# A change to a kernel

A Trainium2 kernel in raw Bass for eight cores. Each change is traced through the code before it is run; then its result is given, and at the end why.

## The inputs

From the reference program:

~~~python
kernel_name = 'mk_macaron_d1_jaxref_4096_70c49c'
~~~

The reference program's inputs, by name, type and shape, before any split over the cores:

~~~text
L0_attn_x: float32 [2, 4096, 4096]
L0_attn_Wq: float32 [4096, 4096]
L0_attn_Wk: float32 [128, 4096]
L0_attn_Wv: float32 [128, 4096]
L0_attn_Wo: float32 [4096, 4096]
L0_ffn_W_base: float32 [4096, 4096]
L0_ffn_b_base: float32 [4096]
L0_ffn_W_router: float32 [8, 4096]
L0_ffn_A: float32 [8, 16, 4096]
L0_ffn_B: float32 [8, 4096, 16]
~~~

## The kernel

This version passes the check below. Parts that the changes do not touch are left out, as marked.

~~~python
import numpy as np
import concourse.bass as bass
import concourse.mybir as mybir
from concourse.bass_utils import run_bass_kernel_spmd
from contextlib import ExitStack
F32 = mybir.dt.float32
BF16 = mybir.dt.bfloat16
AX = mybir.AxisListType
ALU = mybir.AluOpType
ACT = mybir.ActivationFunctionType
D = 4096
NC = 32
H = 32
DH = 128
OWN = 1024
EXT = 1536
NKC = EXT // 128
# ... lines 18 to 20 left out
PE, ACE, DVE, POOL, SP = "tensor", "scalar", "vector", "gpsimd", "sync"
ENGS = (SP, POOL, ACE, DVE, PE)
class Prog:
    def __init__(self):
        self.ops = {e: [] for e in ENGS}
        self.cnt = {e: 0 for e in ENGS}
    def emit(self, e, fn, waits=(), inc=True):
        self.ops[e].append((fn, tuple(t for t in waits if t is not None), e if inc else None, 1))
        if inc:
            self.cnt[e] += 1
        return (e, self.cnt[e])
    def dma(self, e, sem, out, in_, waits=()):
        self.cnt.setdefault(sem, 0)
        self.cnt[sem] += 16
        self.ops[e].append((lambda q, o=out, i=in_: q.dma_start(out=o, in_=i),
                            tuple(t for t in waits if t is not None), sem, 16))
        return (sem, self.cnt[sem])
    def drain(self, e=DVE):
        self.ops[e].append((lambda v: v.drain(), (), None, 0))
    def now(self, e):
        return (e, self.cnt[e]) if self.cnt[e] else None
def resh(ap, shape):
    names = [chr(97 + i) for i in range(len(shape))]
    return ap.rearrange("p (" + " ".join(names) + ") -> p " + " ".join(names),
                        **{n: s for n, s in zip(names, shape)})
class Region:
    def __init__(self, t, off, words):
        self.t, self.off, self.end = t, off, off + words
    def f32(self, words, shape=None):
        o = self.off
        self.off += words
        assert self.off <= self.end, (self.off, self.end)
        ap = self.t[:, o:o + words]
        return resh(ap, shape) if shape else ap
    def bf16(self, n, shape=None):
        ap = self.f32((n + 1) // 2).bitcast(BF16)
        return resh(ap, shape) if shape else ap
# ... lines 58 to 62 left out
    def again(self):
        return Region(self.t, self.off, self.end - self.off)
def build():
    nc = bass.Bass("TRN2", target_bir_lowering=False, dynamic_dma_scratch_size=2048)
    dt = lambda n, s, d=F32, k="ExternalInput": nc.dram_tensor(n, s, d, kind=k).ap()
    xp_h = dt("xp", [12, 128, NC * 128])
    xr_h = dt("xr", [3, NC, 128, 512])
    wb_h = dt("wb", [NC, 128, D])
    wq_h = dt("wq", [NC, 128, D])
# ... lines 72 to 75 left out
    wr_h = dt("wr", [128, NC * 8])
    bs_h = dt("bs", [128, D])
    bb_h = dt("bb", [128, NC])
    cos_h = dt("cosx", [3, 128, 512])
    sin_h = dt("sinx", [3, 128, 512])
    a01_h = dt("a01", [128, 16])
    vm_h = dt("vm", [128, NKC])
    eye_h = dt("eye", [128, 128])
    out_h = dt("out", [2, NC, 128, 512], F32, "ExternalOutput")
    x1h = dt("x1h", [3, NC, 128, 512], F32, "Internal")
    x2h = dt("x2h", [2, NC, 128, 512], F32, "Internal")
    ctx = ExitStack()
    E = ctx.enter_context
    arena = E(nc.sbuf_tensor("arena", [128, AW], F32))
    PS = E(nc.psum_tensor("PS", [128, 4096], F32))
    bank = lambda b: PS[:, b * 512:(b + 1) * 512]
    bankh = lambda b: PS[:, b * 512:(b + 1) * 512].bitcast(BF16)
    pr = Prog()
    root = Region(arena, 0, AW)
    cst = root.sub(1488)
    XCR = [root.sub(8192) for _ in range(3)]
# ... lines 97 to 100 left out
    xc = [r.again().bf16(NC * 512, (NC, 512)) for r in XCR]
# ... lines 102 to 104 left out
    idb = cst.bf16(128)
    onesb = cst.bf16(128)
    onesf = cst.f32(128)
    one1 = cst.f32(1)
    eps1 = cst.f32(1)
    eps4 = cst.f32(1)
    bh = cst.f32(NC)
    vmf = cst.f32(NKC)
    vmb = cst.bf16(NKC)
    a01 = cst.f32(16)
    eyef = cst.f32(128)
    rst = cst.f32(NC * 8)
    ltm = cst.f32(32, (4, 8))
    eq1 = cst.f32(32, (4, 8))
    eq2 = cst.f32(32, (4, 8))
    msk = cst.f32(32, (4, 8))
    m1 = cst.f32(4)
    m2 = cst.f32(4)
    dm = cst.f32(4)
    p1 = cst.f32(4)
    p2 = cst.f32(4)
    rcol = cst.f32(4)
    hwt = cst.bf16(512)
    msb = [cst.f32(128) for _ in range(2)]
    o1 = OR.again()
# ... lines 130 to 143 stand in the diff
    f1["rh"] = rhr.again().f32(1536)
    tabh = [rhr.f32(512) for _ in range(2)]
# ... lines 146 to 152 stand in the diff
    OT = OR.again().bf16(2 * H * 512, (2, H, 512))
    ring2 = [OR.again().f32(8192)[:, k * 512:(k + 1) * 512] for k in range(16)]
    x1r = XCR[1].again()
    f2 = dict(ar=x1r.bf16(NC * 136, (NC, 136)), bb=x1r.bf16(D),
              xs=[x1r.f32(512) for _ in range(4)], tmp=[x1r.f32(512) for _ in range(2)],
              hw=x1r.bf16(OWN))
    kv2 = KVR.again()
    f2.update(acc1=kv2.f32(1024), acc2=kv2.f32(1024), sqs=[kv2.f32(512) for _ in range(2)],
              rh=kv2.f32(1024))
    kvr = KVR.again()
    krb = kvr.bf16(EXT)
    vext = kvr.bf16(NKC * 130, (NKC, 130))
    tab = [[kvr.f32(512) for _ in range(2)] for _ in range(2)]
    att = XCR[2].again()
    sgb = [att.bf16(3072) for _ in range(2)]
# ... lines 168 to 192 stand in the diff
    def load_half(src, dst, tile=None, hf=0):
        k = stg_n[0] % 2
        stg_n[0] += 1
        assert all(q[0] != k for q in stg_q)
        stg_q.append((k, pr.dma(SP, "stg%d" % k, stg[k], src, [stg_free[k]]), dst, tile, hf))
    def cast_half(extra=None, parts=1):
        k, g, dst, tile, hf = stg_q.pop(0)
        ws = [g, extra]
        if tile is not None and tile >= 3 and hf == 0:
            free = wt_done[tile - 3].get("end")
            assert free is not None, tile
            ws.append(free)
        s3 = resh(stg[k], (16, 128))
# ... lines 206 to 210 left out
        stg_free[k] = c
        if tile is not None:
            wt_done[tile]["tok"][hf] = c
        return c
    def stage(src, dst, extra=None, parts=1):
        load_half(src, dst)
        return cast_half(extra, parts)
    wt_n = [0]
    wt_done = {}
    def wload(src, half=None, k=None):
        if half in (None, 0):
            k = wt_n[0]
            wt_n[0] += 1
            wt_done[k] = {"tok": [None, None]}
        w = wring[k % 3]
        for hf in ((0, 1) if half is None else (half,)):
            load_half(src[:, hf * 2048:(hf + 1) * 2048], w[:, hf * 16:(hf + 1) * 16, :], k, hf)
        return k
# ... lines 229 to 231 left out
    def wtile(src, parts=1, half=None, k=None):
        k = wload(src, half, k)
        for _ in ((0, 1) if half is None else (half,)):
            cast_half(None, parts)
        return k
    g_n = [0]
    bank_free = {}
    def kpart(wk, rhs_t, rdy=(), stop=False, chunks=range(NC), g=None, per=None):
        w = wring[wk % 3]
        tk = wt_done[wk]["tok"]
        if g is None:
            g = g_n[0]
            g_n[0] += 1
        b = g % 4
        tok = None
        for n, c in enumerate(chunks):
            ws = []
            if n == 0:
                ws = [tk[0], bank_free.get(b)] + list(rdy)
            if c == 16:
                ws = ws + [tk[1]]
            fin = (n == len(chunks) - 1)
            tok = pr.emit(PE, lambda t, c=c, b=b, w=w, n=n, fin=fin, r=rhs_t: t.matmul(
                bank(b), w[:, c, :], r[:, c, :], start=(n == 0), stop=(fin and stop)), ws, fin)
            if per is not None:
                per(n)
        return g, tok
    ar_free = [None, None]
    def aphase_piece(f, xct, p, rdy, lo=None):
        b = 4 + p // 2
        o = (p % 2) * 256
        tok = None
        for c in range(NC):
            ws = list(rdy) + [ar_free[p // 2]] if c == 0 else []
            tok = pr.emit(PE, lambda t, c=c, b=b, o=o, p=p: t.matmul(
                bank(b)[:, o:o + 136], xct[:, c, p * 128:(p + 1) * 128], f["ar"][:, c, :],
                start=(c == 0), stop=(c == NC - 1)), ws, c == NC - 1)
        return tok
    gt = {"d": None, "a": None, "pe": None}
    def rcolumn(f, t, r_tok, b6_free):
        rh = f["rh"][:, t * 512:(t + 1) * 512]
        tok = None
        for p in range(4):
            tok = pr.emit(PE, lambda q, p=p: q.matmul(
                bank(6)[:, p:p + 1], rh[0:1, p * 128:(p + 1) * 128], one1[0:1, 0:1],
                start=True, stop=True), [r_tok, b6_free, c_set] if p == 0 else [], p == 3)
        return pr.emit(ACE, lambda a: a.activation(rcol, bank(6)[:, 0:4], ACT.Copy), [tok, gt["d"]])
    def gating(f, t, a_tok, rc):
        arv = resh(PS[:, 4 * 512:6 * 512], (4, 256))
        pr.emit(DVE, lambda v: v.tensor_copy(ltm, arv[:, :, 128:136]), [a_tok])
        pr.drain()
        pr.emit(DVE, lambda v: v.reduce_max(m1, ltm, axis=AX.X))
        pr.drain()
        b8 = lambda x: x.unsqueeze(2).broadcast_to([128, 4, 8])
        pr.emit(DVE, lambda v: v.tensor_tensor(eq1, ltm, b8(m1), ALU.is_equal))
        pr.drain()
        pr.emit(DVE, lambda v: v.scalar_tensor_tensor(msk, eq1, -1e30, ltm, ALU.mult, ALU.add))
        pr.drain()
        pr.emit(DVE, lambda v: v.reduce_max(m2, msk, axis=AX.X))
        pr.drain()
        pr.emit(DVE, lambda v: v.tensor_tensor(eq2, msk, b8(m2), ALU.is_equal))
        pr.emit(DVE, lambda v: v.tensor_tensor(dm, m1, m2, ALU.subtract))
# ... lines 294 to 300 stand in the diff
        pr.emit(DVE, lambda v: v.tensor_tensor(eq1, eq1, eq2, ALU.add))
        pr.drain()
        h4 = resh(hwt, (4, 8, 16))
        tok = None
        for p in range(4):
            tok = pr.emit(DVE, lambda v, p=p: v.tensor_tensor(
                h4[:, p], resh(arv[:, p, 0:128], (8, 16)),
                eq1[:, p, :].unsqueeze(2).broadcast_to([128, 8, 16]), ALU.mult), [gt["pe"]] if p == 0 else [])
        gt["d"] = tok
        return tok
    def gtrans(f, t, tok):
        tp = None
        for p in range(4):
            tp = pr.emit(PE, lambda q, p=p: q.transpose(
                bankh(4)[:, p * 128:(p + 1) * 128], hwt[:, p * 128:(p + 1) * 128], idb),
                [tok] if p == 0 else [], p == 3)
        gt["pe"] = tp
        hw = pr.emit(ACE, lambda a: a.activation(
            f["hw"][:, t * 512:(t + 1) * 512], bankh(4)[:, 0:512], ACT.Copy), [tp])
        ar_free[0], ar_free[1] = hw, tok
        return hw
    def bpart(f, of, t, g, hw_tok):
        return pr.emit(PE, lambda q, b=g % 4: q.matmul(
            bank(b), f["bb"][:, of * 128:(of + 1) * 128], f["hw"][:, t * 512:(t + 1) * 512],
            start=False, stop=True), [hw_tok])
# ... lines 326 to 328 left out
    st_tok = {}
    def load_xs(f, n, src, extra=()):
# ... lines 331 to 335 left out
    def evac(f, kind, of, t, g, mm, dst, stat=True):
# ... lines 337 to 342 left out
        if kind == "ffn":
            pr.emit(DVE, lambda v: v.tensor_tensor(
                bank(b), bank(b), f["rh"][:, t * 512:(t + 1) * 512], ALU.mult), [mm, xs_ld[n]])
            pr.drain()
            ev = pr.emit(DVE, lambda v: v.scalar_tensor_tensor(
                xs, bank(b), bh[:, of:of + 1], xs, ALU.add, ALU.add))
        else:
            ev = pr.emit(DVE, lambda v: v.tensor_tensor(xs, bank(b), xs, ALU.add), [mm, xs_ld[n]])
        bank_free[b] = ev
        st = pr.dma(POOL, "st%d" % k, dst, xs, [ev])
        st_tok[(kind, of, t)] = st
        free = [st]
        s = f["sqs"][j]
        if stat == "late":
            sb = s.bitcast(BF16)
            pr.emit(ACE, lambda a: a.activation(sb[:, 0:512], xs, ACT.Copy), [ev, sqs_free[j]])
            sq = pr.emit(ACE, lambda a: a.activation(sb[:, 512:1024], xs, ACT.Square))
            late.setdefault((kind, t), []).append((sb, sq, j))
            free.append(sq)
        elif stat:
            a1 = f["acc1"][:, t * 512:(t + 1) * 512]
            a2 = f["acc2"][:, t * 512:(t + 1) * 512]
            sq = pr.emit(ACE, lambda a: a.activation(s, xs, ACT.Square), [ev, sqs_free[j]])
# ... lines 366 to 373 left out
    def stat_mm(f, kind, t, n, bm_, bs_, ws=()):
        if n == 0:
            for src, b in ((f["acc1"], bm_), (f["acc2"], bs_)):
                pr.emit(PE, lambda q, b=b, s_=src[:, t * 512:(t + 1) * 512]: q.matmul(
                    bank(b), onesf, s_, start=True, stop=False), [acc_tok[(kind, t)]] + list(ws), False)
        sb, sq, j = late[(kind, t)][n]
        pr.emit(PE, lambda q: q.matmul(bank(bm_), onesb, sb[:, 0:512], start=False, stop=(n == 2)), [sq], False)
        tok = pr.emit(PE, lambda q: q.matmul(bank(bs_), onesb, sb[:, 512:1024], start=False, stop=(n == 2)))
        sqs_free[j] = tok
        return tok
    def stat_end(f, t, bm_, bs_, tok):
        a1 = f["acc1"][:, t * 512:(t + 1) * 512]
        a2 = f["acc2"][:, t * 512:(t + 1) * 512]
        pr.emit(ACE, lambda a: a.activation(a1, bank(bm_), ACT.Copy), [tok])
        m = pr.emit(ACE, lambda a: a.activation(a2, bank(bm_), ACT.Square))
        v = pr.emit(DVE, lambda v: v.tensor_tensor(a2, bank(bs_), a2, ALU.subtract), [m])
# ... lines 390 to 499 stand in the diff
    pos = {ot: n for n, ot in enumerate(order)}
    def f1_load(n):
# ... lines 502 to 512 stand in the diff
        of, t, g = pend.pop(0)
        mm = bpart(f1, of, t, g, hw_tok[t] if of < 3 else None)
# ... lines 515 to 547 stand in the diff
        rg_ld[key] = pr.dma(SP, "rg%s" % slot_key, slot, src[t, c:c + 2].rearrange("c p n -> p c n"),
                            [rg_free.get(slot_key)] + list(waits))
    def pair_center(f, key, t, c, slot, slot_key, dst, bm_, m_tok, pe_tok, eng):
        o = dst[:, c:c + 2, :]
        if eng == DVE:
            mean = bank(bm_)
        else:
            mean = f["acc1"][:, t * 512:(t + 1) * 512]
        rg_free[slot_key] = pr.emit(eng, lambda v: v.tensor_tensor(
            o, slot, mean.unsqueeze(1).broadcast_to([128, 2, 512]), ALU.subtract),
            [rg_ld[key], m_tok, pe_tok])
        return rg_free[slot_key]
# ... lines 560 to 567 stand in the diff
            if n >= len(x1_seq):
# ... lines 569 to 575 stand in the diff
    ctr2 = {}
# ... lines 577 to 582 stand in the diff
            t, c = x1_seq[n]
            sk, sl = x1_slot(n)
# ... lines 585 to 603 stand in the diff
    stat_ws = [b6_free[0], b7_free[0], ar_free[0], ar_free[1]]
    def f1_late(t, n, ws=()):
        return stat_mm(f1, "ffn", t, n, MB[t][0], MB[t][1], ws)
    def f1_last(of, t, per=None):
        g, tok = kpart(W[of], xc[t], (), per=per)
        mm = bpart(f1, of, t, g, None)
        return g, tok, mm
    def f1_lev(of, t, g, mm):
        evac(f1, "ffn", of, t, g, mm, x1h[t, of], "late")
        f1_load(pos[(of, t)] + 4)
    def stat_done(t, tok):
        bm[t], bv[t] = stat_end(f1, t, MB[t][0], MB[t][1], tok)
    box = {}
    def at(c0, fn):
        def per(c):
            if c == c0:
                box["tok"] = fn()
        return per
    wcast()
    Wk = wload(wk_h)
    g, tok, mm = f1_last(29, 2)
    f1_lev(29, 2, g, mm)
    g, tok, mm = f1_last(30, 2, at(18, lambda: f1_late(2, 0, stat_ws)))
    f1_lev(30, 2, g, mm)
    g, tok, mm = f1_last(31, 2, at(18, lambda: f1_late(2, 1)))
    f1_lev(31, 2, g, mm)
    xdone[2] = tok
    g, tok, mm = f1_last(29, 0, at(18, lambda: f1_late(2, 2)))
    stat_done(2, box["tok"])
# ... lines 633 to 675 stand in the diff
        pr.emit(DVE, lambda v: v.tensor_tensor(dst[0], cs[0], a2, ALU.mult), [ld, evac_end, r2_tok[t]])
        cs_free[j] = tab_tok[t] = pr.emit(DVE, lambda v: v.tensor_tensor(dst[1], cs[1], a2, ALU.mult))
        pr.drain()
        return dst
    st_all = [st_tok[("ffn", 31, t)] for t in range(3)] + [st_tok[("ffn", 30, 1)], st_tok[("ffn", 29, 1)]]
    def rope(src, tb, dst, t1, t2, eng, ws, wadd=()):
        pr.emit(DVE, lambda v: v.tensor_tensor(t1, src, tb[0], ALU.mult), ws)
        pr.emit(DVE, lambda v: v.tensor_tensor(t2[0:64], src[64:128], tb[1][0:64], ALU.mult))
        e = pr.emit(DVE, lambda v: v.tensor_tensor(t2[64:128], src[0:64], tb[1][64:128], ALU.mult))
        if eng == DVE:
            pr.drain()
        return e, pr.emit(eng, lambda v: v.tensor_tensor(dst, t1, t2, ALU.add), [e] + list(wadd))
# ... lines 688 to 690 left out
    def kv_mm(t, which, per=None):
        w = wring[(Wk if which == 0 else Wv) % 3]
        tk = wt_done[Wk if which == 0 else Wv]["tok"]
        b = kv_bank[t][which]
        tok = None
        for c in range(NC):
            ws = [ctr2[(t, c)]]
            if c == 0:
                ws += [tk[0], bank_free.get(b) if b < 4 else bv[(1, 0)[b - 4]], kv_free.get(b)]
            if c == 16:
                ws += [tk[1]]
            tok = pr.emit(PE, lambda q, c=c: q.matmul(
                bank(b), w[:, c, :], xc[t][:, c, :], start=(c == 0), stop=(c == NC - 1)), ws, c == NC - 1)
            if per is not None:
                per(c)
        kv_pe[(t, which)] = tok
# ... lines 707 to 713 stand in the diff
    vtp = {}
    b7v = [None]
    def v_evac(t):
        b = kv_bank[t][1]
        j = t % 2
        kv_free[b] = pr.emit(DVE, lambda v: v.tensor_tensor(
            vTb[j], bank(b), f1["acc2"][:, t * 512:(t + 1) * 512], ALU.mult),
            [kv_pe[(t, 1)], late_end, vtp.get(j)])
    def v_trans(t):
        b = kv_bank[t][1]
        j = t % 2
        tp = None
        for p in range(4):
            tp = pr.emit(PE, lambda q, p=p: q.transpose(
                bankh(7)[:, p * 128:(p + 1) * 128], vTb[j][:, p * 128:(p + 1) * 128], idb),
                [kv_free[b], ctr0_end, b7v[0]] if p == 0 else [], p == 3)
        vtp[j] = tp
        sl = slice(t * 4, t * 4 + 4)
        pr.emit(DVE, lambda v: v.tensor_tensor(
            vext[:, sl, 0:128], resh(bankh(7)[:, 0:512], (4, 128)),
# ... lines 734 to 766 stand in the diff
    q_ev = {}
    q_rb = {}
    sc_ev = {}
    u_pe = {}
    cmb = {}
    tp_pe = {}
    o_ev = {}
    sb_n = [0]
    sb_free = {}
    av_end = {}
    kv_done = []
    def q_mm(u, per=None):
        h, hf = u // 2, u % 2
        w = wring[WQ[h] % 3]
        tk = wt_done[WQ[h]]["tok"]
        b = u % 2
        tok = None
# ... lines 784 to 811 left out
    def score(u, k):
        hf = u % 2
# ... lines 814 to 816 left out
        tok = None
# ... lines 818 to 829 left out
    def av(u, p):
        hf = u % 2
        b = 5 + p % 2
        base = 2 * (p // 2)
        tok = None
        for i in range(6):
            j = base + i
            sl = ext_slot(4 * hf + j)
            o = s_col(j, p)
            ws = []
            if i == 0:
                ws = [sc_ev[(u, 5)], cmb.get((u, p - 2)) if p >= 2 else cmb.get((u - 1, p + 2))] + kv_done
            tok = pr.emit(PE, lambda q, i=i, sl=sl, o=o: q.matmul(
                bank(b)[:, (i // 2) * 130:(i // 2) * 130 + 130], sgb[u % 2][:, o:o + 128],
                vext[:, sl, :], start=(i % 2 == 0), stop=(i % 2 == 1)), ws, i == 5)
# ... lines 845 to 874 stand in the diff
        for p in range(4):
            tp = pr.emit(PE, lambda q, p=p: q.transpose(
                bankh(7)[:, p * 128:(p + 1) * 128], obf[(u % 2) * 4 + p], idb),
                [cmb[(u, 3)], o_ev.get(u - 1), b7v[0]] if p == 0 else [], p == 3)
        tp_pe[u] = tp
        o_ev[u] = pr.emit(ACE, lambda a: a.activation(OT[:, hf, h, :], bankh(7)[:, 0:512], ACT.Copy),
                          [tp] + o_ws)
    o_ws = []
    def slot(u, filler):
        if u < NU:
# ... lines 885 to 903 stand in the diff
        filler(per)
    SC_AT = [13, 15, 18, 23, 26, 29]
    q_mm(0)
    kv_mm(1, 0)
    wt_done[Wk]["end"] = kv_pe[(1, 0)]
    wcast()
    kv_mm(1, 1)
    wt_done[Wv]["end"] = kv_pe[(1, 1)]
    v_trans(0)
# ... lines 913 to 917 left out
    kv_done = [(DVE, max(v for _, v in kv_done))]
# ... lines 919 to 922 left out
    def wo_k(of, t, rdy=(), per=None, chunks=range(NC), g=None):
        return kpart(WT[of], OT[:, t], rdy, stop=True, chunks=chunks, g=g, per=per)
    for u in range(NU):
        h, hf = u // 2, u % 2
# ... lines 927 to 932 left out
        slot(u, lambda per, u=u: q_mm(u + 1, per))
# ... lines 934 to 958 left out
    pr.ops[POOL].append((lambda q: q.drain(), (z,), None, 0))
# ... lines 960 to 982 left out
        g, mm = wo_k(of, t, [sb_free[2], sb_free[3]] if g_n[0] < 4 else [])
# ... lines 984 to 1006 left out
    def x2_load(k):
        for _ in range(k):
# ... lines 1009 to 1012 left out
            sk, sl = x2_slot(n)
# ... lines 1014 to 1016 left out
    def x2_center(k):
        for _ in range(k):
            n = x2_done[0]
            t, c = x2_seq[n]
            sk, sl = x2_slot(n)
# ... lines 1022 to 1029 left out
            ctr3[(t, c)] = ctr3[(t, c + 1)] = rg_free["x%d" % sk] = pr.emit(
                eng, lambda v, o=o, sl=sl, mean=mean: v.tensor_tensor(
# ... lines 1032 to 1036 left out
    def f2_late(t, n, ws=()):
# ... lines 1038 to 1040 left out
    for of in range(1, 29):
# ... lines 1042 to 1054 left out
        tok = None
# ... lines 1056 to 1081 left out
    def wo_last(of, t, per=None):
        g, mm = wo_k(of, t, (), per=per)
# ... lines 1084 to 1087 left out
    g, mm = wo_last(29, 0)
    wo_lev(29, 0, g, mm)
    g, mm = wo_last(30, 0, at(18, lambda: f2_late(0, 0, b2_ws)))
    wo_lev(30, 0, g, mm)
    g, mm = wo_last(31, 0, at(18, lambda: f2_late(0, 1)))
# ... lines 1093 to 1095 left out
    g, mm = wo_last(29, 1, at(18, lambda: f2_late(0, 2)))
# ... lines 1097 to 1102 left out
    g, mm = wo_last(30, 1, at(18, lambda: f2_late(1, 0, b2_ws)))
# ... lines 1104 to 1108 left out
    g, mm = wo_last(31, 1, at(18, lambda: f2_late(1, 1)))
# ... lines 1110 to 1117 left out
    def rchain2(t):
        rh = f2["rh"][:, t * 512:(t + 1) * 512]
        a2 = f2["acc2"][:, t * 512:(t + 1) * 512]
        ln = pr.emit(ACE, lambda a: a.activation(rh, a2, ACT.Ln, bias=eps4, scale=4.0), [bv2[t]])
# ... lines 1122 to 1134 left out
    def f2_k(of, t, chase=False, per=None):
        g, tok = None, None
# ... lines 1137 to 1154 left out
        pend2.append((of, t, g))
        return tok
    def f2_b():
        of, t, g = pend2.pop(0)
        mm = bpart(f2, of, t, g, hw2[t] if of < 3 else None)
        evac(f2, "ffn", of, t, g, mm, out_h[t, of], stat=False)
        f2_load(fpos[(of, t)] + 4)
        return mm
    f2_k(0, 0, True, at(18, lambda: f2_late(1, 2)))
    stat2_done(1, box["tok"])
    r0 = rchain2(0)
    x2_center(3)
    ar_free[0], ar_free[1] = bv2[0], bv2[1]
    for p in range(4):
        at_ = aphase_piece(f2, xc3[0], p, [ar2_tok])
# ... lines 1170 to 1176 stand in the diff
    r1 = rchain2(1)
    x2_center(7)
    wt_done[WF[0]]["end"] = f2_k(0, 1, True)
    wcast()
    WF[4] = wload(wb_h[4])
    for _ in range(3):
        f2_b()
# ... lines 1184 to 1190 stand in the diff
    wt_done[WF[2]]["end"] = f2_k(2, 1)
    hw2[1] = gtrans(f2, 1, g2)
    f2_k(3, 0)
    pend2.insert(0, pend2.pop())
    for _ in range(4):
        f2_b()
    for of in range(3, 32):
        if of > 3:
            if of + 2 < 32:
                wcast()
            if of + 3 < 32:
                WF[of + 3] = wload(wb_h[of + 3])
# ... lines 1203 to 1213 left out
    with nc.Block() as block:
        def mk(e):
            def run(eng):
                seen = {}
                for fn, waits, sem, by in pr.ops[e]:
                    for (we, wv) in waits:
# ... lines 1220 to 1225 left out
                    if sem is not None:
# ... lines 1227 to 1249 left out
def kernel(L0_attn_x, L0_attn_Wq, L0_attn_Wk, L0_attn_Wv, L0_attn_Wo,
           L0_ffn_W_base, L0_ffn_b_base, L0_ffn_W_router, L0_ffn_A, L0_ffn_B):
    x = np.asarray(L0_attn_x, np.float32)
    B, S, _ = x.shape
    f = lambda a: np.asarray(a, np.float32)
    wr = f(L0_ffn_W_router)
    shared = dict(
# ... lines 1257 to 1264 left out
        bb=np.ascontiguousarray(f(L0_ffn_b_base).reshape(NC, 128).T),
# ... lines 1266 to 1270 left out
    for c in range(8):
# ... lines 1272 to 1295 left out
        m.update(
            xp=np.ascontiguousarray(xs.reshape(12, 128, NC, 128).transpose(0, 3, 2, 1)).reshape(12, 128, NC * 128),
# ... lines 1298 to 1300 left out
            a01=np.ascontiguousarray(np.stack([a0, a1], axis=2).reshape(128, 16)),
# ... lines 1302 to 1312 left out
~~~

## The check

Each version is built for the chip and then run in the instruction-level simulator with its race detector on. The run must end, and the outputs must be finite and agree with the reference within bounds. A version can fail by a data race, a semaphore race, a deadlock, NaN or inf, wrong values, a read of memory that it has not written, or a refusal by the build. The simulator fills memory that was never written with NaN and refuses most reads of bytes that still belong to an earlier tile.

## Change 1, to the kernel above

~~~diff
--- before.py
+++ after.py
@@ -130,14 +130,16 @@
     ring_r = o1.sub(4736)
     ring4 = [ring_r.again().f32(4096)[:, k * 1024:(k + 1) * 1024] for k in range(4)]
     ring4 += [KVR.again().f32(4096)[:, k * 1024:(k + 1) * 1024] for k in range(4)]
+    ring4 += [None] * 4 + [XCR[2].again().f32(8192)[:, k * 1024:(k + 1) * 1024] for k in range(8)]
     f_ar = ring_r.bf16(NC * 136, (NC, 136))
-    f_sq = ring_r.bf16(NC * 128, (NC, 128))
-    f_hs = ring_r.f32(512)
+    f_dg = ring_r.f32(512)
+    f_vc = ring_r.f32(4)
     f1 = dict(ar=f_ar,
               acc1=o1.f32(1536), acc2=o1.f32(1536))
     bbr = o1.sub(2048)
     f1["bb"] = bbr.again().bf16(D)
-    csr = [bbr.f32(512) for _ in range(4)]
+    kt = [bbr.f32(512) for _ in range(2)]
+    csb = [bbr.f32(512) for _ in range(2)]
     hwr = o1.sub(768)
     f1["hw"] = hwr.bf16(EXT)
     rhr = o1.sub(1536)
@@ -146,7 +148,7 @@
     xsr = o1.sub(2048)
     f1["xs"] = [xsr.f32(512) for _ in range(4)]
     tmr = o1.sub(1024)
-    f1["tmp"] = [tmr.f32(512) for _ in range(2)]
+    csr = [tmr.f32(512) for _ in range(2)] + csb
     sqr = o1.sub(1024)
     f1["sqs"] = [sqr.again().f32(1024)[:, k * 512:(k + 1) * 512] for k in range(2)]
     vTb = [sqr.bf16(512) for _ in range(2)]
@@ -168,25 +170,16 @@
     rt1 = [att.f32(512) for _ in range(2)]
     rt2 = [att.f32(512) for _ in range(2)]
     qrb = [att.bf16(512) for _ in range(2)]
-    utm = [att.f32(128) for _ in range(4)]
+    utm = [att.f32(128) for _ in range(8)]
     obf = [att.bf16(128) for _ in range(8)]
-    usm = [att.f32(8) for _ in range(2)]
+    usm = [att.f32(16) for _ in range(2)]
     x2v = XCR[2].again().f32(8192)
     xbuf = [KVR.again().f32(4096), x2v[:, 0:4096], x2v[:, 4096:8192], SGR.again().f32(4096)]
-    pr.dma(SP, "cst", eyef, eye_h)
-    pr.dma(SP, "cst", bh, bb_h)
-    pr.dma(SP, "cst", vmf, vm_h)
-    pr.dma(SP, "cst", a01, a01_h)
-    c_cst = pr.dma(SP, "cst", rst, wr_h)
     pr.emit(DVE, lambda v: v.memset(onesb, 1.0 / D))
     pr.emit(DVE, lambda v: v.memset(onesf, 1.0 / D))
     pr.emit(DVE, lambda v: v.memset(one1, 1.0))
     pr.emit(DVE, lambda v: v.memset(eps1, EPS))
     c_set = pr.emit(DVE, lambda v: v.memset(eps4, 4.0 * EPS))
-    pr.emit(DVE, lambda v: v.tensor_copy(idb, eyef), [c_cst])
-    pr.emit(DVE, lambda v: v.tensor_copy(vmb, vmf))
-    pr.drain()
-    c_con = pr.emit(DVE, lambda v: v.tensor_scalar(bh, bh, 0.5, None, ALU.mult))
     stg_free = [None, None]
     stg_n = [0]
     stg_q = []
@@ -294,7 +287,10 @@
         pr.drain()
         d = pr.emit(DVE, lambda v: v.tensor_tensor(dm, dm, rcol, ALU.mult), [rc])
         pr.emit(ACE, lambda a: a.activation(p1, dm, ACT.Sigmoid, scale=2.0), [d])
-        s = pr.emit(ACE, lambda a: a.activation(p2, dm, ACT.Sigmoid, scale=-2.0))
+        return pr.emit(ACE, lambda a: a.activation(p2, dm, ACT.Sigmoid, scale=-2.0))
+    def gated(f, t, s):
+        arv = resh(PS[:, 4 * 512:6 * 512], (4, 256))
+        b8 = lambda x: x.unsqueeze(2).broadcast_to([128, 4, 8])
         pr.emit(DVE, lambda v: v.scalar_tensor_tensor(eq1, eq1, 2.0, b8(p1), ALU.mult, ALU.mult), [s])
         pr.emit(DVE, lambda v: v.scalar_tensor_tensor(eq2, eq2, 2.0, b8(p2), ALU.mult, ALU.mult))
         pr.drain()
@@ -390,110 +386,123 @@
         return m, v
     xp_ld = {}
     xb_free = [None] * 4
-    A0 = {}
-    def xslot(i):
-        return i % 3 if i < 8 else (0, 3)[i % 2]
+    SLOT = (0, 1, 2, 0, 1, 2, 0, 1, 0, 3, 0, 3)
     def load_piece(i):
-        k = xslot(i)
-        ex = [xb_free[k]]
-        if k == 3:
-            ex += [stg_free[0], stg_free[1]]
-        xp_ld[i] = pr.dma(SP, "xp%d" % k, xbuf[k], xp_h[i], ex)
-    hs_free = [None]
+        k = SLOT[i]
+        for hf in range(2):
+            ex = [stg_free[hf]] if k == 3 else [xb_free[k]]
+            xp_ld[(i, hf)] = pr.dma(SP, "xp%d%s" % (k, "ab"[hf]), xbuf[k][:, hf * 2048:(hf + 1) * 2048],
+                                    xp_h[i][:, hf * 2048:(hf + 1) * 2048], ex)
     msb_free = [None, None]
     b6_free = [None]
     b7_free = [None]
-    sq_free = [None]
+    cast_tok = {}
     mean_tok = {}
     ctr_tok = {}
-    var_tok = {}
     ap_tok = {}
+    def xsl(i, hf=None):
+        t, p = i // 4, i % 4
+        cs = slice(0, NC) if hf is None else slice(hf * 16, hf * 16 + 16)
+        return xc[t][:, cs, p * 128:(p + 1) * 128]
+    def piece_cast(i):
+        k = SLOT[i]
+        for hf in range(2):
+            x = resh(xbuf[k], (NC, 128))[:, hf * 16:hf * 16 + 16, :]
+            cast_tok[(i, hf)] = pr.emit(ACE, lambda a, x=x, hf=hf: a.activation(xsl(i, hf), x, ACT.Copy),
+                                        [xp_ld[(i, hf)]] + ([xb_free[1], xb_free[2]] if i == 8 else []))
     def piece_mean(i):
-        x = xbuf[xslot(i)]
-        pr.emit(POOL, lambda q: q.tensor_tensor(f_hs, x[:, 0:512], x[:, 512:1024], ALU.add),
-                [xp_ld[i], hs_free[0]])
-        tok = pr.now(POOL)
-        for k in range(2, 8):
-            tok = pr.emit(POOL, lambda q, k=k: q.tensor_tensor(
-                f_hs, f_hs, x[:, k * 512:(k + 1) * 512], ALU.add), [tok])
         mm = None
-        for k in range(4):
-            mm = pr.emit(PE, lambda t, k=k: t.matmul(
-                bank(6)[:, 0:128], onesf, f_hs[:, k * 128:(k + 1) * 128], start=(k == 0), stop=(k == 3)),
-                [tok, b6_free[0], c_set] if k == 0 else [], k == 3)
-        hs_free[0] = mm
+        for c in range(NC):
+            ws = [cast_tok[(i, c // 16)]] if c % 16 == 0 else []
+            if c == 0:
+                ws += [b6_free[0], c_set]
+            mm = pr.emit(PE, lambda t, c=c: t.matmul(
+                bank(6)[:, 0:128], onesb, xsl(i)[:, c, :], start=(c == 0), stop=(c == NC - 1)), ws, c == NC - 1)
         j = i % 2
-        mean_tok[i] = b6_free[0] = pr.emit(ACE, lambda a: a.activation(
-            msb[j], bank(6)[:, 0:128], ACT.Copy), [mm, msb_free[j]])
-    def piece_center(i):
-        t, p = i // 4, i % 4
-        k = xslot(i)
-        x = resh(xbuf[k], (NC, 128))
-        o = xc[t][:, :, p * 128:(p + 1) * 128]
-        ws = [mean_tok[i], xp_ld[i]]
-        if i == 8:
-            ws += [xb_free[1], xb_free[2]]
-        ctr_tok[i] = xb_free[k] = msb_free[i % 2] = pr.emit(DVE, lambda v, j=i % 2: v.tensor_tensor(
-            o, x, msb[j].unsqueeze(1).broadcast_to([128, NC, 128]), ALU.subtract), ws)
+        mean_tok[i] = b6_free[0] = pr.emit(DVE, lambda v: v.tensor_copy(msb[j], bank(6)[:, 0:128]), [mm])
+        pr.drain()
+        k = SLOT[i]
+        ctr_tok[i] = xb_free[k] = pr.emit(DVE, lambda v: v.tensor_tensor(
+            xsl(i), resh(xbuf[k], (NC, 128)), msb[j].unsqueeze(1).broadcast_to([128, NC, 128]), ALU.subtract))
         if k == 3:
             stg_free[0] = stg_free[1] = ctr_tok[i]
-    def piece_var(i):
+    def piece_ag(i):
         t, p = i // 4, i % 4
-        o = xc[t][:, :, p * 128:(p + 1) * 128]
-        sq = pr.emit(ACE, lambda a: a.activation(f_sq, o, ACT.Square), [ctr_tok[i], sq_free[0]])
-        mm = None
+        b = 4 + p // 2
+        o = (p % 2) * 256
+        tok = None
         for c in range(NC):
-            mm = pr.emit(PE, lambda q, c=c, p=p: q.matmul(
-                bank(7)[:, p * 128:(p + 1) * 128], onesb, f_sq[:, c, :],
-                start=(c == 0), stop=(c == NC - 1)),
-                [sq, b7_free[0]] if c == 0 else [], c == NC - 1)
-        sq_free[0] = mm
-        var_tok[i] = mm
+            ws = [ctr_tok[i], ar_tok, ar_free[p // 2], b7_free[0]] if c == 0 else []
+            pr.emit(PE, lambda q, c=c: q.matmul(
+                bank(b)[:, o:o + 136], xsl(i)[:, c, :], f1["ar"][:, c, :],
+                start=(c == 0), stop=(c == NC - 1)), ws, False)
+            tok = pr.emit(PE, lambda q, c=c: q.matmul(
+                bank(7)[:, p * 128:(p + 1) * 128], xsl(i)[:, c, :], xsl(i)[:, c, :],
+                start=(c == 0), stop=(c == NC - 1)), [], c == NC - 1)
+        ap_tok[i] = tok
     def rchain(f, t, src, tok):
         rh = f["rh"][:, t * 512:(t + 1) * 512]
-        s = pr.emit(ACE, lambda a: a.activation(rh, src, ACT.Sqrt, bias=eps4, scale=4.0), [tok, c_set])
-        r = pr.emit(DVE, lambda v: v.reciprocal(rh, rh), [s])
-        return s, r
+        ln = pr.emit(ACE, lambda a: a.activation(rh, src, ACT.Ln, bias=eps4, scale=4.0), [tok, c_set])
+        return ln, pr.emit(ACE, lambda a: a.activation(rh, rh, ACT.Exp, scale=-0.5), [ln])
+    dg_free = [None]
+    hw_tok = {}
+    rh_ok = {}
+    gate = {}
+    def gate_a(t):
+        G = resh(bank(7), (4, 128))
+        D4 = resh(f_dg, (4, 128))
+        d = b7_free[0] = pr.emit(DVE, lambda v: v.tensor_tensor(
+            D4, G, eyef.unsqueeze(1).broadcast_to([128, 4, 128]), ALU.mult), [ap_tok[4 * t + 3], dg_free[0]])
+        gate["dg"] = d
+        pr.drain()
+        vc = pr.emit(DVE, lambda v: v.reduce_sum(f_vc, D4, axis=AX.X))
+        ln = pr.emit(ACE, lambda a: a.activation(rcol, f_vc, ACT.Ln, bias=eps4, scale=4.0 / D), [vc, gt["d"]])
+        rc = pr.emit(ACE, lambda a: a.activation(rcol, rcol, ACT.Exp, scale=-0.5), [ln])
+        gate["s"] = gating(f1, t, ap_tok[4 * t + 3], rc)
+    def gate_b(t):
+        mm = pr.emit(PE, lambda q: q.matmul(bank(6), onesf, f_dg, start=True, stop=True),
+                     [gate["dg"], b6_free[0]])
+        dg_free[0] = mm
+        b6_free[0], rh_ok[t] = rchain(f1, t, bank(6), mm)
+    def gate_c(t):
+        gate["hw"] = gated(f1, t, gate["s"])
+    def gate_d(t):
+        hw = gtrans(f1, t, gate["hw"])
+        hw_tok[t] = (ACE, max(hw[1], bb_tok[1], rh_ok[t][1]))
     load_piece(0)
+    pr.dma(SP, "cst", eyef, eye_h)
+    pr.dma(SP, "cst", bh, bb_h)
+    pr.dma(SP, "cst", vmf, vm_h)
+    pr.dma(SP, "cst", a01, a01_h)
+    c_cst = pr.dma(SP, "cst", rst, wr_h)
+    piece_cast(0)
+    pr.emit(DVE, lambda v: v.tensor_copy(idb, eyef), [c_cst])
+    pr.emit(DVE, lambda v: v.tensor_copy(vmb, vmf))
+    pr.emit(DVE, lambda v: v.tensor_scalar(bh, bh, 0.5, None, ALU.mult))
+    memz = pr.emit(DVE, lambda v: v.memset(f1["acc1"], 0.0))
+    memz = pr.emit(DVE, lambda v: v.memset(f1["acc2"], 0.0))
+    pr.ops[POOL].append((lambda q: q.drain(), (memz,), None, 0))
+    W = {}
+    W[0] = wtile(wb_h[0])
+    piece_mean(0)
+    load_piece(1)
+    load_piece(2)
+    piece_cast(1)
+    piece_mean(1)
+    piece_cast(2)
+    piece_mean(2)
+    load_piece(3)
+    piece_cast(3)
+    piece_mean(3)
     pr.emit(ACE, lambda a: a.activation(f1["ar"][:, :, 128:136], resh(rst, (NC, 8)), ACT.Copy), [c_cst])
     stage(wa_h[:, 0:2048], f1["ar"][:, 0:16, 0:128])
     ar_tok = stage(wa_h[:, 2048:4096], f1["ar"][:, 16:32, 0:128])
-    load_piece(1)
-    load_piece(2)
-    W = {}
-    W[0] = wtile(wb_h[0])
-    memz = pr.emit(DVE, lambda v: v.memset(f1["acc1"], 0.0))
-    memz = pr.emit(DVE, lambda v: v.memset(f1["acc2"], 0.0))
-    pr.ops[POOL].append((lambda q: q.drain(), (memz,), None, 0))
-    def piece_work(i):
-        piece_center(i)
-        ap_tok[i] = aphase_piece(f1, xc[i // 4], i % 4, [ctr_tok[i], ar_tok])
-        piece_var(i)
-    LD_AFTER = {4: 7, 5: 9, 6: 8, 8: 10, 9: 11}
-    bb_tok = [None]
-    piece_mean(0)
-    for i in range(4):
-        if i + 1 < 8:
-            piece_mean(i + 1) if i + 1 in xp_ld else None
-        piece_work(i)
-        if i == 0:
-            load_piece(3)
-            W[1] = wtile(wb_h[1])
-        if i == 1:
-            load_piece(4)
-            W[2] = wtile(wb_h[2])
-        if i == 2:
-            load_piece(5)
-            stage(bs_h[:, 0:2048], resh(f1["bb"], (NC, 128))[:, 0:16, :])
-            bb_tok[0] = stage(bs_h[:, 2048:4096], resh(f1["bb"], (NC, 128))[:, 16:32, :])
-        if i == 3:
-            load_piece(6)
-    hw_tok = {}
-    def tile_gate(t):
-        s, r = rchain(f1, t, bank(7), var_tok[4 * t + 3])
-        b7_free[0] = s
-        rc = b6_free[0] = rcolumn(f1, t, r, b6_free[0])
-        hw_tok[t] = gtrans(f1, t, gating(f1, t, ap_tok[4 * t + 3], rc))
+    load_piece(4)
+    piece_cast(4)
+    W[1] = wtile(wb_h[1])
+    load_piece(5)
+    piece_cast(5)
+    W[2] = wtile(wb_h[2])
     order = [(of, t) for t in range(3) for of in range(3)]
     order += [(of, t) for of in range(3, 29) for t in range(3)]
     order += [(of, t) for t in (2, 0, 1) for of in range(29, 32)]
@@ -502,11 +511,9 @@
         if n < len(order):
             of, t = order[n]
             load_xs(f1, n, xr_h[t, of])
-    for n in range(4):
-        f1_load(n)
     pend = []
-    def f1_k(of, t, rdy=()):
-        g, tok = kpart(W[of], xc[t], rdy)
+    def f1_k(of, t, rdy=(), per=None):
+        g, tok = kpart(W[of], xc[t], rdy, per=per)
         pend.append((of, t, g))
         return tok
     def f1_b():
@@ -515,33 +522,65 @@
         evac(f1, "ffn", of, t, g, mm, x1h[t, of])
         f1_load(pos[(of, t)] + 4)
         return mm
-    for t in range(3):
-        nxt = list(range(4 * t + 4, 4 * t + 8)) if t < 2 else []
-        rdy = [ctr_tok[4 * t + 3], bb_tok[0]]
-        for of in range(3):
-            if of == 0:
-                tile_gate(t)
-            wt_done[W[of]]["end"] = f1_k(of, t, rdy)
-            if nxt and of < 3:
-                i = nxt.pop(0)
-                if i not in mean_tok:
-                    piece_mean(i)
-                if i + 1 < 12 and i + 1 in xp_ld and i + 1 not in mean_tok:
-                    piece_mean(i + 1)
-                piece_work(i)
-                if i in LD_AFTER:
-                    load_piece(LD_AFTER[i])
-        while pend:
-            f1_b()
-        while nxt:
-            i = nxt.pop(0)
-            if i not in mean_tok:
-                piece_mean(i)
-            if i + 1 < 12 and i + 1 in xp_ld and i + 1 not in mean_tok:
-                piece_mean(i + 1)
-            piece_work(i)
-            if i in LD_AFTER:
-                load_piece(LD_AFTER[i])
+    def first(of, t, per=None):
+        wt_done[W[of]]["end"] = f1_k(of, t, [ctr_tok[4 * t + 3]], per)
+    first(0, 0)
+    piece_mean(4)
+    piece_ag(0)
+    piece_ag(1)
+    first(1, 0)
+    piece_mean(5)
+    piece_ag(2)
+    piece_ag(3)
+    load_piece(6)
+    piece_cast(6)
+    stage(bs_h[:, 0:2048], resh(f1["bb"], (NC, 128))[:, 0:16, :])
+    bb_tok = stage(bs_h[:, 2048:4096], resh(f1["bb"], (NC, 128))[:, 16:32, :])
+    load_piece(7)
+    piece_cast(7)
+    for n in range(4):
+        f1_load(n)
+    piece_mean(6)
+    first(2, 0)
+    gate_a(0)
+    piece_mean(7)
+    gate_c(0)
+    load_piece(8)
+    load_piece(9)
+    piece_cast(8)
+    piece_cast(9)
+    first(0, 1, lambda c: gate_b(0) if c == 4 else None)
+    gate_d(0)
+    piece_mean(8)
+    load_piece(10)
+    for _ in range(3):
+        f1_b()
+    piece_mean(9)
+    load_piece(11)
+    piece_ag(4)
+    piece_ag(5)
+    first(1, 1)
+    piece_cast(10)
+    piece_cast(11)
+    piece_ag(6)
+    piece_ag(7)
+    piece_mean(10)
+    first(2, 1)
+    gate_a(1)
+    piece_mean(11)
+    gate_c(1)
+    first(0, 2, lambda c: gate_b(1) if c == 4 else None)
+    gate_d(1)
+    for _ in range(3):
+        f1_b()
+    piece_ag(8)
+    piece_ag(9)
+    first(1, 2)
+    piece_ag(10)
+    piece_ag(11)
+    gate_a(2)
+    first(2, 2, lambda c: gate_b(2) if c == 12 else None)
+    gate_c(2)
     rg_ld = {}
     rg_free = {}
     def pair_load(key, src, t, c, slot, slot_key, waits):
@@ -560,8 +599,10 @@
     x1_seq = [(t, c) for t in (2, 0, 1) for c in range(0, NC, 2)]
     x1_n = [0]
     def x1_slot(n):
-        k = n % 8 if n < 32 else n % 4
+        k = n % 8 if n < 32 else (n - 24 if 36 <= n < 44 else n % 4)
         return k, resh(ring4[k], (2, 512))
+    def x1_ready(n):
+        return n - 8 if n < 36 else (n - 12 if n >= 44 else 0)
     def x1_load(k):
         for _ in range(k):
             n = x1_n[0]
@@ -569,7 +610,7 @@
                 return
             t, c = x1_seq[n]
             sk, sl = x1_slot(n)
-            pair_load(n, x1h, t, c, sl, sk, [st_tok[("ffn", c, t)], st_tok[("ffn", c + 1, t)]] + rg_ws)
+            pair_load(n, x1h, t, c, sl, sk, [st_tok[("ffn", c, t)], st_tok[("ffn", c + 1, t)]] + rg_ws + [halo[0]])
             x1_n[0] += 1
     bm = {}
     bv = {}
@@ -577,6 +618,13 @@
     xdone = {}
     MB = {2: (6, 4), 0: (7, 5), 1: (6, 4)}
     x1_done = [0]
+    halo = [None]
+    cs_free = [None, None]
+    cs_ld = {}
+    def cs_load(t, j, waits=()):
+        cs = csr[2 * j:2 * j + 2]
+        pr.dma(SP, "cs%d" % j, cs[0], cos_h[t], [cs_free[j]] + list(waits))
+        cs_ld[t] = pr.dma(SP, "cs%d" % j, cs[1], sin_h[t])
     def x1_center(k):
         for _ in range(k):
             n = x1_done[0]
@@ -585,19 +633,26 @@
             ctr2[(t, c)] = ctr2[(t, c + 1)] = pair_center(
                 f1, n, t, c, sl, sk, xc[t], MB[t][0], bm[t], xdone[t], POOL if n % 4 == 3 else DVE)
             x1_done[0] += 1
-            while x1_n[0] < len(x1_seq) and x1_n[0] - (8 if x1_n[0] < 36 else 4) <= n:
+            while x1_n[0] < len(x1_seq) and x1_ready(x1_n[0]) <= n and not (x1_n[0] == 36 and halo[0] is None):
                 x1_load(1)
-    rg_ws = [hw_tok[2], sq_free[0], hs_free[0], xb_free[0]]
+    rg_ws = [dg_free[0], xb_free[0], pr.now(PE), pr.now(ACE)]
     W[3] = wtile(wb_h[3])
     W[4] = wtile(wb_h[4])
     W[5] = wload(wb_h[5])
+    f1_k(3, 0)
+    gate_d(2)
+    for _ in range(3):
+        f1_b()
     for of in range(3, 29):
         wcast()
         if of + 3 < 32:
             W[of + 3] = wload(wb_h[of + 3])
         for t in range(3):
-            tok = f1_k(of, t)
+            if (of, t) != (3, 0):
+                tok = f1_k(of, t)
             f1_b()
+            if (of, t) == (20, 0):
+                cs_load(2, 0)
             if of == 25:
                 x1_load(4 if t == 0 else 2)
         wt_done[W[of]]["end"] = tok
@@ -633,43 +688,43 @@
     x1_center(2)
     f1_lev(29, 0, g, mm)
     g, tok, mm = f1_last(30, 0, at(18, lambda: f1_late(0, 0, stat_ws)))
-    x1_center(5)
+    x1_center(4)
     f1_lev(30, 0, g, mm)
     g, tok, mm = f1_last(31, 0, at(18, lambda: f1_late(0, 1)))
-    x1_center(5)
+    x1_center(4)
     f1_lev(31, 0, g, mm)
     xdone[0] = tok
     g, tok, mm = f1_last(29, 1, at(18, lambda: f1_late(0, 2)))
     wt_done[W[29]]["end"] = tok
     x1_center(4)
-    c2_end = [pr.now(DVE)]
     stat_done(0, box["tok"])
     f1_lev(29, 1, g, mm)
     wcast()
     Wv = wload(wv_h)
     g, tok, mm = f1_last(30, 1)
     wt_done[W[30]]["end"] = tok
-    x1_center(5)
+    x1_center(2)
+    c2_end = [pr.now(DVE)]
+    x1_center(2)
     f1_lev(30, 1, g, mm)
     wcast()
     WQ = {0: wload(wq_h[0])}
     g, tok, mm = f1_last(31, 1, at(18, lambda: f1_late(1, 0, c2_end)))
     wt_done[W[31]]["end"] = tok
-    x1_center(5)
+    x1_center(3)
     f1_lev(31, 1, g, mm)
     wcast()
     xdone[1] = tok
     f1_end = tok
     kv_free = {}
-    cs_free = [None, None]
     tab_tok = {}
     r2_tok = {}
     evac_end = pr.now(DVE)
+    cs_load(0, 1, [mm])
     def tables(t, j):
         a2 = f1["acc2"][:, t * 512:(t + 1) * 512]
         cs = csr[2 * j:2 * j + 2]
-        pr.dma(SP, "cs%d" % j, cs[0], cos_h[t], [f1_end, cs_free[j]])
-        ld = pr.dma(SP, "cs%d" % j, cs[1], sin_h[t])
+        ld = cs_ld[t]
         ln = pr.emit(ACE, lambda a: a.activation(a2, a2, ACT.Ln, bias=eps1, scale=1.0), [bv[t]])
         r2_tok[t] = pr.emit(ACE, lambda a: a.activation(a2, a2, ACT.Exp, scale=-0.5), [ln])
         dst = tabh if t == 2 else tab[t]
@@ -707,7 +762,7 @@
         return tok
     def k_evac(t, tb):
         b = kv_bank[t][0]
-        e, k = rope(bank(b), tb, krb[:, t * 512:(t + 1) * 512], f1["tmp"][0], f1["tmp"][1], DVE,
+        e, k = rope(bank(b), tb, krb[:, t * 512:(t + 1) * 512], kt[0], kt[1], DVE,
                     [kv_pe[(t, 0)]] + kvr_ws)
         kv_free[b] = e
         kv_ev[(t, 0)] = k
@@ -734,33 +789,34 @@
             vmb[:, sl].unsqueeze(2).broadcast_to([128, 4, 128]), ALU.mult), [tp])
         kv_ev[(t, 1)] = b7v[0] = pr.emit(DVE, lambda v: v.tensor_copy(
             vext[:, sl, 128:129], vmb[:, sl].unsqueeze(2)))
-    WQ[1] = wload(wq_h[1])
     def late1(c):
         if c in (10, 18):
             box["tok"] = f1_late(1, 1 if c == 10 else 2)
     kv_mm(2, 0, late1)
     late_end = box["tok"]
-    x1_center(3)
+    x1_center(4)
     stat_done(1, late_end)
     tb2 = tables(2, 0)
-    x1_center(3)
+    cs_load(1, 0)
+    x1_center(7)
     ctr0_end = pr.now(DVE)
     kvr_ws = [rg_free[k] for k in range(4, 8)]
-    kv_mm(2, 1)
+    halo[0] = kv_mm(2, 1)
+    x1_load(8)
     k_evac(2, tb2)
     bank_free[0] = kv_free[0]
-    x1_center(4)
     kv_mm(0, 0)
     v_evac(2)
     bank_free[1] = kv_free[1]
-    x1_center(3)
+    x1_center(5)
+    WQ[1] = wload(wq_h[1])
     tb0 = tables(0, 1)
     kv_mm(0, 1)
     v_trans(2)
     k_evac(0, tb0)
     x1_center(4)
     v_evac(0)
-    x1_center(5)
+    x1_center(7)
     pr.emit(DVE, lambda v: v.memset(vext[:, :, 129:130], 0.0))
     NU = 2 * H
     q_pe = {}
@@ -845,30 +901,39 @@
         u_pe[(u, p)] = tok
         if p == 3:
             av_end[u] = tok
-    def combine(u, p):
+    def combine(u, w):
         hf = u % 2
-        b = 5 + p % 2
-        U = bank(b)
-        j = p % 2
-        sm = usm[j]
-        s0 = U[:, 128:129]
-        win = bass.AP(s0.tensor, s0.offset, [s0.ap[0], (130, 2), (130, 2)])
-        Q = hf * 4 + p
-        ob = obf[(u % 2) * 4 + p]
-        pr.emit(DVE, lambda v: v.reduce_sum(sm[:, 0:2], win, axis=AX.X), [u_pe[(u, p)]])
-        pr.drain()
-        pr.emit(DVE, lambda v: v.reciprocal(sm[:, 2:4], sm[:, 0:2]))
-        pr.drain()
-        pr.emit(DVE, lambda v: v.tensor_tensor(sm[:, 4:6], sm[:, 2:4], a01[:, 2 * Q:2 * Q + 2], ALU.mult))
-        pr.drain()
-        pr.emit(DVE, lambda v: v.tensor_tensor(sm[:, 6:7], sm[:, 4:5], sm[:, 5:6], ALU.add))
-        t1, t2 = utm[2 * j], utm[2 * j + 1]
-        pr.emit(DVE, lambda v: v.tensor_scalar(t1, U[:, 0:128], sm[:, 4:5], None, ALU.mult))
-        pr.drain()
-        pr.emit(DVE, lambda v: v.scalar_tensor_tensor(t2, U[:, 130:258], sm[:, 6:7], t1, ALU.mult, ALU.add))
-        pr.drain()
-        cmb[(u, p)] = pr.emit(DVE, lambda v: v.scalar_tensor_tensor(
-            ob, U[:, 260:388], sm[:, 5:6], t2, ALU.mult, ALU.add), [tp_pe.get(u - 2)])
+        sm = usm[w]
+        s0 = bank(5)[:, 128:129]
+        win = bass.AP(s0.tensor, s0.offset, [s0.ap[0], (512, 2), (130, 2), (130, 2)])
+        Q = hf * 4 + 2 * w
+        pr.emit(DVE, lambda v: v.reduce_sum(resh(sm[:, 0:4], (2, 2)), win, axis=AX.X), [u_pe[(u, 2 * w + 1)]])
+        pr.drain()
+        pr.emit(DVE, lambda v: v.reciprocal(sm[:, 4:8], sm[:, 0:4]))
+        pr.drain()
+        m = pr.emit(DVE, lambda v: v.tensor_tensor(sm[:, 8:12], sm[:, 4:8], a01[:, 2 * Q:2 * Q + 4], ALU.mult),
+                    [t1_done.get((u - 1, w))])
+        pr.drain()
+        m2 = resh(sm[:, 8:12], (2, 2))
+        pr.emit(DVE, lambda v: v.tensor_tensor(sm[:, 12:14].unsqueeze(2), m2[:, :, 0:1], m2[:, :, 1:2], ALU.add))
+        t1 = []
+        for i in range(2):
+            t = pr.emit(ACE, lambda a, i=i: a.activation(
+                utm[4 * w + i], bank(5 + i)[:, 0:128], ACT.Copy, scale=sm[:, 8 + 2 * i:9 + 2 * i]),
+                [m, cmb.get((u - 1, 2 * w + i))])
+            t1.append(t)
+        t1_done[(u, w)] = t1[1]
+        pr.drain()
+        for i in range(2):
+            U = bank(5 + i)
+            t1a, t2a = utm[4 * w + i], utm[4 * w + 2 + i]
+            ob = obf[(u % 2) * 4 + 2 * w + i]
+            pr.emit(DVE, lambda v, U=U, t1a=t1a, t2a=t2a, i=i: v.scalar_tensor_tensor(
+                t2a, U[:, 130:258], sm[:, 12 + i:13 + i], t1a, ALU.mult, ALU.add), [t1[i]])
+            pr.drain()
+            cmb[(u, 2 * w + i)] = pr.emit(DVE, lambda v, U=U, t2a=t2a, ob=ob, i=i: v.scalar_tensor_tensor(
+                ob, U[:, 260:388], sm[:, 9 + 2 * i:10 + 2 * i], t2a, ALU.mult, ALU.add), [tp_pe.get(u - 2)])
+    t1_done = {}
     def trans(u):
         h, hf = u // 2, u % 2
         tp = None
@@ -885,19 +950,17 @@
             q_rope(u)
         def per(c):
             if u >= 1 and u - 1 < NU:
-                if c == 0:
+                if c == 1:
                     av(u - 1, 0)
-                    combine(u - 1, 0)
                 if c == 4:
                     av(u - 1, 1)
-                    combine(u - 1, 1)
-                if c == 16:
+                    combine(u - 1, 0)
+                if c == 17:
                     av(u - 1, 2)
-                    combine(u - 1, 2)
                 if c == 21:
                     av(u - 1, 3)
-                    combine(u - 1, 3)
-            if u >= 2 and u - 2 < NU and c == 2:
+                    combine(u - 1, 1)
+            if u >= 2 and u - 2 < NU and c == 8:
                 trans(u - 2)
             if u < NU and c in SC_AT:
                 score(u, SC_AT.index(c))
@@ -1170,7 +1233,7 @@
     f2_k(1, 0)
     rc2 = rcolumn(f2, 0, r0, None)
     b6_free[0] = rc2
-    g2 = gating(f2, 0, at_, rc2)
+    g2 = gated(f2, 0, gating(f2, 0, at_, rc2))
     x2_center(6)
     f2_k(2, 0)
     hw2[0] = gtrans(f2, 0, g2)
@@ -1184,7 +1247,7 @@
     for p in range(4):
         at_ = aphase_piece(f2, xc3[1], p, [])
     rc2 = rcolumn(f2, 1, r1, b6_free[0])
-    g2 = gating(f2, 1, at_, rc2)
+    g2 = gated(f2, 1, gating(f2, 1, at_, rc2))
     wt_done[WF[1]]["end"] = f2_k(1, 1)
     wcast()
     WF[5] = wload(wb_h[5])
~~~

### Trace

1. Hunks in order.
   - ring4 gains slots 12..19 over XCR[2]. ring_r now holds f_ar, f_dg and f_vc. bbr holds kt and csb. csr[0:2] takes tmr.
   - att: utm goes to 8 tiles, usm to 16 columns. Constants are loaded later.
   - Gating is split into gating and gated.
   - Pieces load in halves. piece_cast (ACE), piece_mean (PE and DVE) and piece_ag (banks 4, 5, 7) replace the old piece functions.
   - gate_a..gate_d are new. The opening schedule is rewritten by hand.
   - The x1 ring gets a `halo` gate. cs_load is moved early. x1_center counts change.
   - combine handles two p at once with ACE help. av/combine/trans trigger points move. f2 calls gated.

2. Space. ring_r: 2176+512+4 = 2692 of 4736 words. bbr: 4×512 = 2048 exactly. att: 3072+1024+1024+512+1024+512+32 = 7200 of 8192. All fit.

3. Piece buffers. SLOT is 0,1,2,0,1,2,0,1,0,3,0,3. Piece 3 waits ctr_tok[0], 4 waits ctr_tok[1], 5 waits ctr_tok[2], 6 waits ctr_tok[3], 7 waits ctr_tok[4], 8 waits ctr_tok[6], 10 waits ctr_tok[8]. Each center follows the mean matmuls, which wait both cast halves, so the ACE read is also finished. Piece 9 waits stg_free of each half, and piece 11 waits ctr_tok[9] through stg_free. Does piece_cast(8) overwrite slots 1 and 2, which share XCR[2]? It is emitted after piece_mean(7) and waits xb_free[1] = ctr_tok[7] and xb_free[2] = ctr_tok[5]. Closed.

4. Same-engine hazard on msb: `tensor_copy(msb[j]...)`, `pr.drain()`, then the subtract. The center carries no wait, but the copy before it on DVE waits mm, which follows the casts and so the loads. The write of xsl also comes after the mean matmuls read it.

5. PSUM starts. piece_ag interleaves groups in bank b (4 or 5) and bank 7. Each bank has one open group at a time: piece p finishes its 32 chunks before p+1. The Trainium skill's PSUM page says first_mm clears bits over the bank, not data, so finished columns survive.

6. Mathematics of G. The bank 7 block is x^T x, and multiplying by eye leaves the diagonal. onesf (1/D) sums it into a broadcast variance. The row sum with scale 4/D gives the same per partition. Exp(-0.5·Ln(4var+4eps)) equals the old reciprocal of the square root. In-place Ln then Exp waits `[ln]` both times.

7. Gate buffers. f_dg is rewritten in gate_a(1) under dg_free from gate_b(0), and in gate_a(2) under gate_b(1). f_vc: gating's `[rc]` wait on DVE puts the next reduce_sum after the ACE read. Bank 7: b7_free = the masking op, waited by piece_ag(4) and piece_ag(8). Banks 4/5: piece_ag(4) follows gate_d(0), which sets ar_free. Bank 6: gate_b waits mean_tok[7], and piece_mean(8) waits the Ln. No free token is missing.

8. Pending outputs. (0,0),(1,0),(2,0),(0,1) fill banks 0..3 before three f1_b. Then (1,1),(2,1),(0,2) and three more; then (1,2),(2,2),(3,0), gate_d(2), and three f1_b. The loop skips the K part of (3,0) and pops it. There are never more than four open, and bank_free exists at each reuse. The max in hw_tok assumes bb_tok is an ACE token; the cast engine is in left-out lines 206 to 210.

9. Could ACE block? piece_cast(8) and (9) precede gate_b(0)'s Ln. They need ctr 6, ctr 7 and the bs stage casts, all from earlier PE, DVE and ACE work. piece_cast(10)/(11) need ctr 8 and ctr 9, emitted before. SP's load 11 follows xs loads whose stores need only the three earlier evacuations. No cycle.

10. The x1 ring. rg_ws takes dg_free, ctr_tok[10] and current PE and ACE counts, covering f_ar, f_dg and f_vc. Center counts: 2+4+4+4 = 14, then 2 = 16 (c2_end, t=2 finished before bank 6 is reused), 2 = 18, 3 = 21, 4 = 25, 7 = 32, 5 = 37, 4 = 41, 7 = 48. This equals len(x1_seq). At 32, slots 4..7 have had their last reads (n=28..31), so kvr_ws is right. x1_n stops at 36. After kv_mm(2,1) returns its token, x1_load(8) brings 36..43 into slots 12..19. n=44 reuses slot 0 after center 32.

11. Are slots 12..19 overwritten by attention tiles too early? Slot 15 (words 3072..4095) covers rt1, and center 39 reads it on POOL. kv_mm(1,·) waits ctr2 of every chunk, and its evacuations wait kv_pe before q_rope on DVE as far as the order shows; lines 913 to 917 are unprinted. ACE writes of sgb depend on later scores. Closed on printed lines.

12. Tables. csb overlies bb; cs_load(0,1) waits mm, the last bpart, issued after all bb reads. cs_load(2,0) writes tmr, whose former user tmp served k_evac. cs_load(1,0) waits cs_free[0]. kt is written after kv_pe, past the last bpart.

13. combine. The window strides 512,130,130 from bank 5 column 128 give four sums, matching the (2,2) output. Columns 8..11 hold the two weight pairs and 12,13 their sums, so the old formula is preserved. ACE reads bank 5 after m; DVE reads bank 5 after t1[0] while ACE may be on bank 6, and bank 6 after t1[1], so they never share a bank. av(u,2) waits cmb[(u,0)]; av(u,3) waits cmb[(u,1)]; av(u+1,0) and av(u+1,1) wait the next two. usm is guarded by t1_done and utm by cmb of u-1. The [P,1] ACE scale is an operand ScalarE takes.

14. trans now fires at c == 8. obf reuse in combine(u) needs tp_pe[u-2], emitted one slot earlier. The fillers of the tail slots are left out, so whether each calls index 8 is unseen.

15. Forecast: a pass. The riskiest access is the ring extension into XCR[2]; `halo[0] = kv_mm(2, 1)` orders its loads, and the ctr2 waits of kv_mm(1,·) order its later reuse. Remaining doubt sits in left-out lines.

Verdict before the run: it passes the check (chance of passing: 77 in 100).

### Result

The version passed the check. It also gave the right result on a Trainium2 chip.

## Why change 1 passed

A near version failed with a data race:

~~~text
RaceCondition: Single-core race (core 0)
WRITE(arena) without proper synchronization with prior op READ(arena) which is PE instruction #4355, but this WRITE is only synchronized with PE instructions through #4354. The current op is SDMA packets on HWDGE queue of SP (qSPDynamicHW) engines 0,1,2,3,4,5,6,7,8,9,10,11,12,13,14,15 (#231 on engine 0).
Prior Instruction I-13786 :  PE Matmult out=[dt.float32@PS_set+1536:[[4096, 128], [1, 512]]] in=[dt.bfloat16@arena_set+72352:[[113568, 128], [1, 512]], dt.bfloat16@arena_set+71712:[[113568, 128], [1, 128]]] start_tensor_calc=False stop_tensor_calc=True tile_size=(128, 128) tile_position=(0, 0)  update:S[s_tensor]++1
[cut]
~~~

From that version to this one:

~~~diff
--- before.py
+++ after.py
@@ -721,5 +721,5 @@
     r2_tok = {}
     evac_end = pr.now(DVE)
-    cs_load(0, 1, [f1_end])
+    cs_load(0, 1, [mm])
     def tables(t, j):
         a2 = f1["acc2"][:, t * 512:(t + 1) * 512]
~~~

The easiest break is the early table load. `csb` is the second half of `bbr`, and `f1["bb"]` covers the same 2048 words. `csb` overlies the bb columns for `of` 16 to 31. `cs_load(0, 1, [mm])` now stands right after the last FFN tile.

`mm` is the token of `bpart` for (31, 1), the last reader of bb. `f1_end` is the token of the K matmuls, one PE increment earlier. The near version waited on `f1_end`. Its message shows exactly that gap: a read by PE #4355, synchronization only through #4354. The printed matmul is (31, 1): its operands lie 640 bf16 elements apart, which is 128 for the end of bb plus 512 for t = 1 in `hw`. The writer is on SP's queue; from that column it is likely the `sin_h` load into the last quarter.

The old code also waited `f1_end`, but inside `tables`. `tables(2, 0)` wrote only columns for `of` 0 to 15, and `tables(0, 1)` came after SP waits on centers that depend on later PE work (likely its cover).

The rule comes from code and message: a DMA overwriting an operand must wait on something that covers its last reader, here that reader's own increment; an earlier increment does not.

The trace in hindsight. The forecast was right. Step 12 decided it: it names the overlay of `csb` on bb and the wait on `mm`, the line that separates this version from the racing one. Step 15 ranked the ring extension as riskier, where no run shows a fault. Step 8 (the engine of the cast), step 11 (lines between the last k evacuation and the rope) and step 14 (tail fillers) rested on left-out lines, and step 9 assumed the queue of the xs loads. The simulator pass settles these for this program there, and the correct chip result agrees.

To carry over. When a load is moved earlier into a buffer that overlies a matmul operand, check that its wait covers the last matmul that reads that operand, here by the `bpart` token `mm`, and is not an earlier one such as the token of the K matmuls just before it.
